# Deeper software pipelining of the quantised feed-forward phase: buffer rotation and engine order

A Trainium2 kernel in raw Bass, reviewed for correctness before it was run.

## The reference

~~~python
import numpy as np
import jax
import jax.numpy as jnp
def _softmax(x, axis=-1):
    return jax.nn.softmax(x, axis=axis)
def _gelu(x):
    return jax.nn.gelu(x, approximate=True)
def _silu(x):
    return jax.nn.silu(x)
def _sigmoid(x):
    return jax.nn.sigmoid(x)
def _layernorm(x, axis=-1, eps=1e-05):
    m = jnp.mean(x, axis=axis, keepdims=True)
    v = jnp.var(x, axis=axis, keepdims=True)
    return (x - m) / jnp.sqrt(v + eps)
def _scatter_add(tgt, idx, src, axis=0):
    return tgt.at[idx].add(src)
def _segment_sum(src, seg, n):
    return jax.ops.segment_sum(src, seg, n)
kernel_name = 'mk_seq_preln_d1_jaxref_r2_d8caa2'
def setup_inputs(seed: int=0):
    np.random.seed(seed)
    _w = jnp.asarray
    def _L0_attn_setup():
        import jax, jax.numpy as jnp
        import numpy as np
        EMBED_DIM = 512
        NUM_HEADS = 16
        HEAD_DIM = EMBED_DIM // NUM_HEADS
        FEATURE_EPS = 1e-06
        DEN_EPS = 1e-06
        key = jax.random.key(seed)
        k_x, k_qw, k_qb, k_ow, k_ob = jax.random.split(key, 5)
        b, l = (2, 1024)
        x = jax.random.normal(k_x, (b, l, EMBED_DIM), dtype=jnp.float32)
        s = 1.0 / np.sqrt(EMBED_DIM)
        qkv_w = jax.random.uniform(k_qw, (3 * EMBED_DIM, EMBED_DIM), minval=-s, maxval=s, dtype=jnp.float32)
        qkv_b = jax.random.uniform(k_qb, (3 * EMBED_DIM,), minval=-s, maxval=s, dtype=jnp.float32)
        out_w = jax.random.uniform(k_ow, (EMBED_DIM, EMBED_DIM), minval=-s, maxval=s, dtype=jnp.float32)
        out_b = jax.random.uniform(k_ob, (EMBED_DIM,), minval=-s, maxval=s, dtype=jnp.float32)
        return {'x': x, 'qkv_w': qkv_w, 'qkv_b': qkv_b, 'out_w': out_w, 'out_b': out_b}
    _L0_attn_in = _L0_attn_setup()
    def _L0_ffn_setup():
        import jax, jax.numpy as jnp
        import numpy as np
        EPS = 1e-05
        key = jax.random.key(seed)
        kx, kw, kb = jax.random.split(key, 3)
        B, S, K, N = (8, 4096, 512, 512)
        x = jax.random.normal(kx, (B, S, K), dtype=jnp.float32)
        W = jax.random.normal(kw, (N, K), dtype=jnp.float32) * 0.02
        weight_scale = jnp.maximum(jnp.max(jnp.abs(W), axis=1, keepdims=True) / 127.0, EPS)
        weight_int8 = jnp.clip(jnp.round(W / weight_scale), -128, 127).astype(jnp.int8)
        bias = jax.random.normal(kb, (N,), dtype=jnp.float32) * 0.01
        return {'x': x, 'weight_int8': weight_int8, 'weight_scale': weight_scale, 'bias': bias}
    _L0_ffn_in = _L0_ffn_setup()
    _d = {'L0_attn_x': _L0_attn_in['x'], 'L0_attn_qkv_w': _L0_attn_in['qkv_w'], 'L0_attn_qkv_b': _L0_attn_in['qkv_b'], 'L0_attn_out_w': _L0_attn_in['out_w'], 'L0_attn_out_b': _L0_attn_in['out_b'], 'L0_ffn_weight_int8': _L0_ffn_in['weight_int8'], 'L0_ffn_weight_scale': _L0_ffn_in['weight_scale'], 'L0_ffn_bias': _L0_ffn_in['bias']}
    _x0 = _d['L0_attn_x']
    _d['L0_attn_x'] = jax.random.normal(jax.random.fold_in(jax.random.key(seed), 1), (8, 1024, 512), dtype=_x0.dtype)
    del _x0
    return _d
def reference(L0_attn_x, L0_attn_qkv_w, L0_attn_qkv_b, L0_attn_out_w, L0_attn_out_b, L0_ffn_weight_int8, L0_ffn_weight_scale, L0_ffn_bias):
    def _L0_attn_ref(x, qkv_w, qkv_b, out_w, out_b):
        import jax, jax.numpy as jnp
        import numpy as np
        EMBED_DIM = 512
        NUM_HEADS = 16
        HEAD_DIM = EMBED_DIM // NUM_HEADS
        FEATURE_EPS = 1e-06
        DEN_EPS = 1e-06
        b, l, e = x.shape
        qkv = (x @ qkv_w.T + qkv_b).reshape(b, l, 3, NUM_HEADS, HEAD_DIM)
        qkv = jnp.transpose(qkv, (2, 0, 3, 1, 4))
        q, k, v = (qkv[0], qkv[1], qkv[2])
        q = jax.nn.relu(q) + FEATURE_EPS
        k = jax.nn.relu(k) + FEATURE_EPS
        kv = jnp.cumsum(jnp.einsum('bhld,bhle->bhlde', k, v), axis=2)
        k_cum = jnp.cumsum(k, axis=2)
        num = jnp.einsum('bhld,bhlde->bhle', q, kv)
        den = jnp.maximum(jnp.einsum('bhld,bhld->bhl', q, k_cum)[..., None], DEN_EPS)
        out = num / den
        out = jnp.transpose(out, (0, 2, 1, 3)).reshape(b, l, e)
        return out @ out_w.T + out_b
    def _L0_ffn_ref(x, weight_int8, weight_scale, bias):
        import jax, jax.numpy as jnp
        import numpy as np
        EPS = 1e-05
        B, S, K = x.shape
        x2 = x.reshape(-1, K)
        x_scale = jnp.maximum(jnp.abs(x2).max() / 127.0, EPS)
        x_int8 = jnp.clip(jnp.round(x2 / x_scale), -128, 127).astype(jnp.int8)
        acc_i32 = jax.lax.dot_general(x_int8, weight_int8.T, dimension_numbers=(((1,), (0,)), ((), ())), preferred_element_type=jnp.int32)
        out = acc_i32.astype(jnp.float32) * x_scale * weight_scale.T
        out = out + bias
        return out.reshape(B, S, -1)
    x = L0_attn_x
    x = x + _L0_attn_ref(_layernorm(x, axis=-1), L0_attn_qkv_w, L0_attn_qkv_b, L0_attn_out_w, L0_attn_out_b)
    x = x + _L0_ffn_ref(_layernorm(x, axis=-1), L0_ffn_weight_int8, L0_ffn_weight_scale, L0_ffn_bias)
    return x
_drawn_inputs = setup_inputs
def setup_inputs(seed=0):
    import zlib
    import numpy as np
    out = dict(_drawn_inputs(seed))
    spreads = {}
    factors = {'L0_attn_qkv_b': 3.677, 'L0_ffn_bias': 6.282}
    for name, (base, spread) in spreads.items():
        noise = np.random.default_rng([zlib.crc32(name.encode()), seed]).standard_normal(out[name].shape)
        drawn = base * np.exp(spread * noise) if base else spread * noise
        out[name] = jnp.asarray(drawn.astype(out[name].dtype))
    for name, factor in factors.items():
        out[name] = (out[name] * factor).astype(out[name].dtype)
    return out
~~~

## The kernel before

This version passed the check below.

Parts that the change does not touch are left out, as marked.

~~~python
from contextlib import ExitStack
import numpy as np
import concourse.bass as bass
from concourse import mybir
ALU = mybir.AluOpType
ACT = mybir.ActivationFunctionType
AX = mybir.AxisListType
F32 = mybir.dt.float32
F32R = mybir.dt.float32r
BF16 = mybir.dt.bfloat16
I8 = mybir.dt.int8
I32 = mybir.dt.int32
P = 128
LN_EPS = 1e-05
FEATURE_EPS = 1e-06
DEN_EPS = 1e-06
SCALE_EPS = 1e-05
INT8_MAX = 127.0
ROUND_MAGIC = 12582912.0
def build(nc, x, qkv_wt, qk_b, v_b, out_wt, out_b, ffn_wt, ffn_scale, ffn_bias, out):
    B, L, E = x.shape
    HEADS = 16
    D = E // HEADS
    EC = E // P
    CHUNK = P
    CB = L // CHUNK
    GROUP = 2
    GT = GROUP * CHUNK
    N = B * CB
    HG = HEADS // 4
    QK = 2 * HG
    VW = D + 1
    HB = HEADS // 2
    AHEAD = 2 * GROUP
    LN_STEPS = 5
    x_t = x.rearrange("b (c p) e -> (b c) p e", p=P)
    out_t = out.rearrange("b (c p) e -> (b c) p e", p=P)
    x1_spill = nc.dram_tensor("x1_spill", (N, P, E), F32, kind="Internal").ap()
    def tile_of(dram, n):
        return dram[n] if isinstance(n, int) else dram[bass.ds(n, 1)].rearrange("a p e -> (a p) e")
    with ExitStack() as top:
        def sem(name):
            return top.enter_context(nc.semaphore(name))
        def buf(stack, name, shape, dt=F32):
            return stack.enter_context(nc.sbuf_tensor(name, shape, dt))
# ... lines 46 to 99 left out
        def batches(eng, body):
            body(0, True, False)
            with eng.Fori(1, B - 1) as b:
                body(b, False, False)
            body(B - 1, False, True)
        with ExitStack() as one:
            w_hi = buf(one, "w_hi", [P, EC, 3 * E], F32R)
# ... lines 107 to 140 left out
            def bank(name, shape):
                return one.enter_context(nc.psum_tensor(name, shape, F32))
# ... lines 143 to 147 left out
            UNITS = [[("xt", 0)] + [("qk", i) for i in range(6)],
# ... lines 149 to 151 left out
            assert len(order) % 2 == 0
            block = one.enter_context(nc.Block())
            @block.sync
            def _(sp):
# ... lines 156 to 170 left out
                def store_x1(b, c):
                    sp.wait_ge(x1_ready, upto(b, c))
                    sp.dma_start(tile_of(x1_spill, b * CB + c), xs[:, c % CB, :]).then_inc(x1_stored[c % CB], 16)
                def body(b, first, last):
                    for c in range(CB):
                        if first and c == 0:
                            continue
                        store_x1(b, c - 1)
                        if last and c > 0:
                            continue
                        p = (c - 1) % CB
# ... lines 182 to 188 left out
            @block.gpsimd
            def _(pool):
                pool.memset(ident[:, :], 0.0).then_inc(pool_consts, 1)
                pool.memset(state[:, :, :, :], 0.0).then_inc(pool_consts, 1)
                pool.memset(v1[:, :, :, :, :], 1.0).then_inc(pool_consts, 1)
                pool.wait_ge(pool_consts, 3)
                pool.affine_select(out=ident[:, :], in_=ident[:, :], compare_op=ALU.not_equal, fill=1.0,
                                   base=0, pattern=[[-1, P]], channel_multiplier=1).then_inc(pool_consts, 1)
                def add_bias(b, c):
                    pool.wait_ge(xn_ready, upto(b, c))
                    pool.tensor_tensor(xs[:, c % CB, :], xs[:, c % CB, :], o_bias[:, :], ALU.add).then_inc(xb_ready, 1)
                pool.wait_ge(consts_loaded[2], 16)
                for c in range(AHEAD):
                    add_bias(0, c)
                def body(b, first, last):
                    for c in range(CB):
                        for r in range(4):
                            pool.wait_ge(sc_copied, upto(b, c, 4, r + 1))
                            pool.nop(nofuse=True)
                            pool.affine_select(out=am[:, r, :, :], in_=am[:, r, :, :], compare_op=ALU.is_ge,
                                               fill=0.0, base=0, pattern=[[0, HG], [1, CHUNK]],
                                               channel_multiplier=-1).then_inc(masked, 1)
                            if r == 1 and not (last and c >= CB - AHEAD):
                                add_bias(b, c + AHEAD)
                batches(pool, body)
            @block.tensor
            def _(pe):
# ... lines 216 to 228 left out
                def transpose_x(b, c):
                    dst = take_bank(b, "xt", c, 0)
                    pe.wait_ge(xn_ready, upto(b, c))
                    for i in range(EC):
                        mm = pe.transpose(dst[:, i * P:(i + 1) * P], xn[:, c % GROUP, i * P:(i + 1) * P], ident[:, :])
                    mm.then_inc(xt_ready, 1)
                def project_qk(b, g, i):
                    f = ((i + HG) % QK) * P
# ... lines 237 to 240 left out
                    for n, (k, wp, xp) in enumerate(terms):
                        mm = pe.matmul(dst[:, 0:GT], wp[:, k, f:f + P], xp[:, g % 2, k, :],
                                       start=(n == 0), stop=(n == len(terms) - 1))
                    mm.then_inc(qk_ready, 1)
                def project_v(b, g, j):
                    dst = take_bank(b, "v", GROUP * g + j, j)
                    terms = [(k, wp, xp) for k in range(EC) for wp, xp in ((w_hi, xt_hi), (w_lo, xt_hi), (w_hi, xt_lo))]
                    for n, (k, wp, xp) in enumerate(terms):
                        mm = pe.matmul(dst, xp[:, g % 2, k, j * P:(j + 1) * P], wp[:, k, 2 * E:3 * E],
                                       start=(n == 0), stop=(n == len(terms) - 1))
                    mm.then_inc(v_ready, 1)
                def project(b, g, u):
                    (project_qk if u[0] == "qk" else project_v)(b, g, u[1])
                def place(c):
                    return (c // GROUP) % 2, slice(c % GROUP * P, (c % GROUP + 1) * P)
                def scores(b, c, r, first):
# ... lines 257 to 261 left out
                    for g in range(HG):
                        mm = pe.matmul(sc[:, r % 2, g, :], k_t[D * r:D * (r + 1), par, g, at],
                                       q_t[D * r:D * (r + 1), par, g, at], start=True, stop=True)
                    mm.then_inc(sc_ready, 1)
                def transpose_attn(b, c):
                    pe.wait_ge(attn_ready, upto(b, c, 2))
                    if c % CB < CB - 1:
                        pe.wait_ge(kn_copied, upto_inner(b, c))
                    for i in range(EC):
                        mm = pe.transpose(misc[:, i * P:(i + 1) * P],
                                          attn[:, 4 * i:4 * i + 4, :].rearrange("p h d -> p (h d)"), ident[:, :])
                    mm.then_inc(at_ready, 1)
                def project_out(b, c):
                    pe.wait_ge(at_lo_done, upto(b, c))
                    terms = [(k, wp, xp) for k in range(EC) for wp, xp in ((wo_hi, at_hi), (wo_lo, at_hi), (wo_hi, at_lo))]
                    for n, (k, wp, xp) in enumerate(terms):
                        mm = pe.matmul(misc[:, :], xp[:, k, :], wp[:, k, :], start=(n == 0), stop=(n == len(terms) - 1))
                    mm.then_inc(op_ready, 1)
                def transpose_keys(b, c, first):
                    par, at = place(c)
                    if not (first and c == 0):
                        pe.wait_ge(x1_ready, upto(b, c - 1))
                    for g in range(HG):
                        mm = pe.transpose(misc[:, g * P:(g + 1) * P], k_t[:, par, g, at], ident[:, :])
                    mm.then_inc(kn_ready, 1)
                def outputs(b, c, half, first):
                    par, at = place(c)
                    if not (first and c == 0):
                        pe.wait_ge(attn_ready, upto(b, c - 1, 2, half + 1))
                    if half == 0:
                        pe.wait_ge(v_done, upto(b, c))
                        pe.wait_ge(masked, upto(b, c, 4))
                    clear = True
                    if c > 0:
                        pe.wait_ge(s_updated, upto_inner(b, c - 1, 2, half + 1))
                        for i in range(2):
                            g = 2 * half + i
                            pe.matmul(o[:, half, i * 4 * VW:(i + 1) * 4 * VW], q_t[:, par, g, at],
                                      state[:, g, :, :].rearrange("p h w -> p (h w)"),
                                      start=clear, stop=False, skip_group_check=True)
                            clear = False
                    for n in range(HB):
                        h = half * HB + n
                        mm = pe.matmul(o[:, half, n * VW:(n + 1) * VW], am[:, h % 4, h // 4, :], v1[:, par, c % GROUP, h, :],
                                       start=clear, stop=(n == HB - 1), skip_group_check=True)
                        clear = False
                    mm.then_inc(o_ready, 1)
                def keys_values(b, c, half, first):
                    par, _at = place(c)
# ... lines 311 to 314 left out
                    for i in range(2):
                        g = 2 * half + i
                        mm = pe.matmul(st[:, i * 4 * VW:(i + 1) * 4 * VW], kn[:, g, :],
                                       v1[:, par, c % GROUP, 4 * g:4 * g + 4, :].rearrange("p h w -> p (h w)"),
                                       start=True, stop=True)
                    mm.then_inc(st_ready, 1)
                pe.wait_ge(pool_consts, 4)
                for c in range(GROUP):
# ... lines 323 to 327 left out
                for c in range(GROUP, AHEAD):
                    transpose_x(0, c)
                def body(b, first, last):
                    if not first:
                        last_user[:] = [("v", j, j) for j in range(2)]
                    for c in range(CB):
                        g = c // GROUP + 1
                        todo = [] if last and g >= CB // GROUP else UNITS[c % GROUP][1:]
                        def projections(n):
                            for u in todo[:n]:
                                project(b, g, u)
                            del todo[:n]
                        todo = list(todo)
                        if not (last and c >= CB - AHEAD):
                            transpose_x(b, c + AHEAD)
                        scores(b, c, 0, first)
# ... lines 344 to 368 left out
            def _(act):
                consts = [(qk_bias[:, :], qk_b),
                          (v_bias[:, :], v_b.partition_broadcast(P)),
                          (o_bias[:, :], out_b.partition_broadcast(P)),
                          (dq_row[:, :], ffn_scale.rearrange("n a -> (n a)").partition_broadcast(P)),
                          (fb_row[:, :], ffn_bias.partition_broadcast(P)),
                          (ffn_i8[:, :, :], ffn_wt.rearrange("(c p) n -> p c n", p=P))]
                for s, (dst, src) in zip(consts_loaded, consts):
# ... lines 377 to 408 left out
                act.wait_ge(consts_loaded[5], 16)
                act.activation(ffn_w[:, :, :], ffn_i8[:, :, :].bitcast(I8), ACT.Copy).then_inc(ffn_w_ready, 1)
                act.wait_ge(pool_consts, 4)
                act.activation(ident_bf[:, :], ident[:, :], ACT.Copy).then_inc(ffn_w_ready, 1)
                def body(b, first, last):
                    for c in range(CB):
                        if not (last and c >= CB - AHEAD):
                            split_x(b, c + AHEAD)
                        copy_scores(b, c, 0, first)
# ... lines 418 to 422 left out
                        if c < CB - 1:
                            act.wait_ge(kn_ready, upto_inner(b, c))
                            act.activation(kn[:, :, :], misc[:, :].rearrange("p (g n) -> p g n", g=HG),
                                           ACT.Copy).then_inc(kn_copied, 1)
                        if c % GROUP == 1 and not (last and c // GROUP + 3 >= CB // GROUP):
                            ln_root(b, c // GROUP + 3)
                batches(act, body)
                split_attn(B - 1, CB - 1)
            @block.vector
            def _(dve):
                def ln_moments(b, g, first):
# ... lines 434 to 437 left out
                    for j in range(GROUP):
                        dve.wait_ge(ln_stats, upto(b, GROUP * g + j))
                        dve.nop(nofuse=True)
                        dve.bn_aggr(mv[:, j, :], stats[:, j, :]).then_inc(ln_mv, 1)
                    dve.wait_ge(ln_mv, upto(b, GROUP * g + 1))
                    dve.tensor_scalar(ve[:, :], mv[:, :, 1], LN_EPS, None, ALU.add).then_inc(ln_var, 1)
                def ln_normalise(b, g):
                    n = b * (CB // GROUP) + g
                    dve.wait_ge(ln_sqrt, n + 1)
                    dve.reciprocal(r0[:, :], sq[:, :]).then_inc(ln_step, 1)
                    dve.wait_ge(ln_step, n * LN_STEPS + 1)
                    dve.tensor_tensor(t0[:, :], r0[:, :], r0[:, :], ALU.mult).then_inc(ln_step, 1)
                    dve.wait_ge(ln_step, n * LN_STEPS + 2)
                    dve.tensor_tensor(t1[:, :], t0[:, :], ve[:, :], ALU.mult).then_inc(ln_step, 1)
                    dve.wait_ge(ln_step, n * LN_STEPS + 3)
                    dve.tensor_scalar(t2[:, :], t1[:, :], -0.5, 1.5, ALU.mult, ALU.add).then_inc(ln_step, 1)
                    dve.wait_ge(ln_step, n * LN_STEPS + 4)
                    dve.tensor_tensor(rstd[:, :], r0[:, :], t2[:, :], ALU.mult).then_inc(ln_step, 1)
                    dve.wait_ge(ln_step, n * LN_STEPS + 5)
                    for j in range(GROUP):
# ... lines 458 to 460 left out
                        dve.tensor_scalar(xn[:, j, :], xs[:, c % CB, :], mv[:, j, 0:1], rstd[:, j:j + 1],
                                          ALU.subtract, ALU.mult).then_inc(xn_ready, 1)
                def split_x(b, c):
                    par, at = (c // GROUP) % 2, slice(c % GROUP * P, (c % GROUP + 1) * P)
                    dve.wait_ge(xt_hi_done, upto(b, c))
                    dve.tensor_tensor(xt_lo[:, par, :, at], unit[:, unit_bank[("xt", c % GROUP)], :].rearrange("p (c n) -> p c n", c=EC),
                                      xt_hi[:, par, :, at].bitcast(F32), ALU.subtract).then_inc(xt_lo_done, 1)
                def finish_projection(b, g, u):
                    kind, i = u
                    if kind == "qk":
                        f = (i + HG) % QK
                        dve.wait_ge(qk_ready, upto(b, GROUP * g, QK // GROUP, i + 1))
                        dve.tensor_scalar((k_t if i < HG else q_t)[:, g % 2, i % HG, :], unit[:, unit_bank[u], 0:GT],
                                          qk_bias_eps[:, f:f + 1], FEATURE_EPS, ALU.add, ALU.max).then_inc(qk_done, 1)
                    else:
                        dve.wait_ge(v_ready, upto(b, GROUP * g + i))
                        dve.tensor_tensor(v1[:, g % 2, i, :, 0:D], unit[:, unit_bank[u], :].rearrange("p (h d) -> p h d", h=HEADS),
                                          v_bias[:, :].rearrange("p (h d) -> p h d", h=HEADS), ALU.add).then_inc(v_done, 1)
                def split_attn(b, c):
                    dve.wait_ge(at_hi_done, upto(b, c))
                    dve.tensor_tensor(at_lo[:, :, :], misc[:, :].rearrange("p (c n) -> p c n", c=EC),
                                      at_hi[:, :, :].bitcast(F32), ALU.subtract).then_inc(at_lo_done, 1)
                def residual(b, c):
                    dve.wait_ge(op_ready, upto(b, c))
                    dve.wait_ge(xb_ready, upto(b, c))
                    dve.tensor_tensor(xs[:, c % CB, :], misc[:, :], xs[:, c % CB, :], ALU.add).then_inc(x1_ready, 1)
                def x1_moments(b, c):
                    p = c % CB
# ... lines 489 to 505 left out
                def normalise(b, c, half, first):
# ... lines 507 to 509 left out
                    dve.tensor_tensor(attn[:, half * HB:(half + 1) * HB, :],
                                      o[:, half, 0:HB * VW].rearrange("p (h w) -> p h w", w=VW)[:, :, 0:D],
                                      rden[:, half, :].unsqueeze(2).to_broadcast([P, HB, D]), ALU.mult).then_inc(attn_ready, 1)
                def add_to_state(b, c, half):
                    dve.wait_ge(st_ready, upto_inner(b, c, 2, half + 1))
                    if c > 0:
                        dve.wait_ge(s_updated, upto_inner(b, c - 1, 2, half + 1))
                    for r in range(4):
# ... lines 518 to 521 left out
                        else:
                            ins = dve.tensor_tensor(own, new, own, ALU.add)
                    ins.then_inc(s_updated, 1)
                ln_moments(0, 0, True)
                ln_normalise(0, 0)
                dve.wait_ge(consts_loaded[0], 16)
                dve.tensor_scalar(qk_bias_eps[:, :], qk_bias[:, :], FEATURE_EPS, None, ALU.add).then_inc(bias_ready, 1)
                for c in range(GROUP):
                    split_x(0, c)
                for i in range(EC):
                    dve.wait_ge(w_hi_done, i + 1)
                    dve.tensor_tensor(w_lo[:, i, :], stage[:, i % 2, :], w_hi[:, i, :].bitcast(F32), ALU.subtract
                                      ).then_inc(w_lo_done, 1)
                ln_moments(0, 1, True)
                ln_normalise(0, 1)
                for h in range(2):
                    dve.wait_ge(w_hi_done, EC + h + 1)
                    dve.tensor_tensor(wo_lo[:, 2 * h:2 * h + 2, :], stage[:, h, 0:2 * E].rearrange("p (c n) -> p c n", c=2),
                                      wo_hi[:, 2 * h:2 * h + 2, :].bitcast(F32), ALU.subtract).then_inc(w_lo_done, 1)
                dve.wait_ge(bias_ready, 1)
                dve.wait_ge(consts_loaded[1], 16)
                dve.wait_ge(pool_consts, 4)
                for j in range(GROUP):
                    for u in UNITS[j][1:]:
                        finish_projection(0, 0, u)
                ln_moments(0, 2, True)
                for c in range(GROUP, AHEAD):
                    split_x(0, c)
                ln_normalise(0, 2)
                def body(b, first, last):
                    for c in range(CB):
                        g = c // GROUP + 1
                        todo = [] if last and g >= CB // GROUP else list(UNITS[c % GROUP][1:])
                        def projections(n):
                            for u in todo[:n]:
                                finish_projection(b, g, u)
                            del todo[:n]
                        next_ln = c % GROUP == 1 and not (last and g + 2 >= CB // GROUP)
                        if not (last and c >= CB - AHEAD):
                            split_x(b, c + AHEAD)
                        if not (first and c == 0):
# ... lines 563 to 570 left out
                            ln_normalise(b, g + 2)
                        if not (first and c == 0):
                            x1_moments(b, c - 1)
                            if c == 0:
                                keep_stats(b - 1)
                        den_max(b, c, 0)
                        den_reciprocal(b, c, 0)
                        if c % GROUP == 0:
                            projections(1)
                        normalise(b, c, 0, first)
                        den_max(b, c, 1)
                        den_reciprocal(b, c, 1)
                        normalise(b, c, 1, first)
                        if c < CB - 1:
                            add_to_state(b, c, 0)
                        projections(1)
                        if c < CB - 1:
                            add_to_state(b, c, 1)
                        projections(len(todo))
                batches(dve, body)
                split_attn(B - 1, CB - 1)
                residual(B - 1, CB - 1)
                x1_moments(B - 1, CB - 1)
                keep_stats(B - 1)
        with ExitStack() as two:
            RING = CB
            ve_all = buf(two, "ve_all", [P, N])
            sq_all = buf(two, "sq_all", [P, N])
            r0_all = buf(two, "r0_all", [P, N])
            t0_all = buf(two, "t0_all", [P, N])
            t1_all = buf(two, "t1_all", [P, N])
            t2_all = buf(two, "t2_all", [P, N])
            rstd_all = buf(two, "rstd_all", [P, N])
            above = buf(two, "above", [P, N])
            below = buf(two, "below", [P, N])
            far = buf(two, "far", [P, N])
            absmax = buf(two, "absmax", [P, N])
            row_max = buf(two, "row_max", [P, 1])
            all_max = buf(two, "all_max", [P, 1])
            x_scale = buf(two, "x_scale", [P, 1])
            inv_scale = buf(two, "inv_scale", [P, 1])
            affine = buf(two, "affine", [P, B, 2, CB])
            cur = buf(two, "cur", [P, 2, CB])
            dq = buf(two, "dq", [P, E])
            x1 = buf(two, "x1", [P, RING, E])
            x1b = buf(two, "x1b", [P, 2, E])
            u = buf(two, "u", [P, 2, E])
            xq = buf(two, "xq", [P, 2, E], BF16)
            xq_t = buf(two, "xq_t", [P, 2, EC, P], BF16)
            y = buf(two, "y", [P, 2, E])
            res = buf(two, "res", [P, 4, E])
            tp = [two.enter_context(nc.psum_tensor(f"tp{i}", [P, 2 * EC, P], BF16)) for i in range(2)]
            acc = [two.enter_context(nc.psum_tensor(f"acc{i}", [P, E], F32)) for i in range(2)]
            x1_loaded = [sem(f"x1_loaded{i}") for i in range(RING)]
            res_stored = [sem(f"res_stored{i}") for i in range(4)]
            step2 = sem("step2")
            root_ready = sem("root_ready")
            all_max_ready = sem("all_max_ready")
            row_max_ready = sem("row_max_ready")
            affine_ready = sem("affine_ready")
            dq_ready = sem("dq_ready")
            cur_ready = sem("cur_ready")
            u_ready = sem("u_ready")
            xq_ready = sem("xq_ready")
            tp_ready = sem("tp_ready")
            xq_t_ready = sem("xq_t_ready")
            acc_ready = sem("acc_ready")
            y_ready = sem("y_ready")
            x1b_ready = sem("x1b_ready")
            res_ready = sem("res_ready")
            block2 = two.enter_context(nc.Block())
            def rounds(eng, body):
                body(0, True, False)
                with eng.Fori(1, B - 1) as i:
                    body(i, False, False)
                body(B - 1, False, True)
            LEAD = RING - 2
            @block2.sync
            def _(sp):
                for t in range(LEAD):
                    sp.dma_start(x1[:, t, :], x1_spill[t]).then_inc(x1_loaded[t], 16)
                def body(i, first, last):
                    for t in range(RING):
                        if not (last and t + LEAD >= RING):
                            p = (t + LEAD) % RING
                            if not (first and t + LEAD < RING):
                                sp.wait_ge(x1b_ready, upto(i, t + LEAD - RING))
                                sp.wait_ge(u_ready, upto(i, t + LEAD - RING))
                            sp.dma_start(x1[:, p, :], tile_of(x1_spill, i * RING + (t + LEAD))).then_inc(x1_loaded[p], 16)
                        sp.wait_ge(res_ready, upto(i, t))
                        sp.dma_start(tile_of(out_t, i * RING + t), res[:, t % 4, :]).then_inc(res_stored[t % 4], 16)
                rounds(sp, body)
                for s in res_stored:
                    sp.wait_ge(s, 16 * (N // 4))
            @block2.gpsimd
            def _(pool):
                pool.wait_ge(row_max_ready, 1)
                pool.partition_all_reduce(all_max[:, :], row_max[:, :], P, bass.bass_isa.ReduceOp.max).then_inc(all_max_ready, 1)
                def body(i, first, last):
                    for t in range(RING):
                        pool.wait_ge(x1_loaded[t], (i + 1) * 16)
                        if not (first and t < 2):
                            pool.wait_ge(res_ready, upto(i, t - 2))
                        pool.tensor_tensor(x1b[:, t % 2, :], x1[:, t, :], fb_row[:, :], ALU.add).then_inc(x1b_ready, 1)
                rounds(pool, body)
            @block2.tensor
            def _(pe):
                def transpose(i, t, first):
                    pe.wait_ge(xq_ready, upto(i, t))
                    if not (first and t < 2):
                        pe.wait_ge(xq_t_ready, upto(i, t - 2))
                    for k in range(EC):
                        mm = pe.transpose(tp[t % 2][:, k, :], xq[:, t % 2, k * P:(k + 1) * P], ident_bf[:, :])
                    mm.then_inc(tp_ready, 1)
                def multiply(i, t, first):
                    pe.wait_ge(xq_t_ready, upto(i, t))
                    if not (first and t < 2):
                        pe.wait_ge(y_ready, upto(i, t - 2))
                    for k in range(EC):
                        mm = pe.matmul(acc[t % 2][:, :], xq_t[:, t % 2, k, :], ffn_w[:, k, :], start=(k == 0), stop=(k == EC - 1))
                    mm.then_inc(acc_ready, 1)
                pe.wait_ge(ffn_w_ready, 2)
                transpose(0, 0, True)
                def body(i, first, last):
                    for t in range(RING):
                        if not (last and t == RING - 1):
                            transpose(i, t + 1, first)
                        multiply(i, t, first)
                rounds(pe, body)
            @block2.scalar
            def _(act):
                act.wait_ge(step2, 1)
                act.activation(sq_all[:, :], ve_all[:, :], ACT.Sqrt).then_inc(root_ready, 1)
                act.wait_ge(affine_ready, 2)
                def fetch(i, first):
                    if not first:
                        act.wait_ge(u_ready, upto(i, -1))
                    src = affine[:, i] if isinstance(i, int) else affine[:, bass.ds(i, 1)].rearrange("p a s c -> p (a s) c")
                    act.activation(cur[:, :, :], src, ACT.Copy).then_inc(cur_ready, 1)
                    act.wait_ge(cur_ready, i + 1)
                def scale_tile(i, t, first):
                    act.wait_ge(x1_loaded[t], (i + 1) * 16)
                    if not (first and t < 2):
                        act.wait_ge(xq_ready, upto(i, t - 2))
                    act.activation(u[:, t % 2, :], x1[:, t, :], ACT.Identity, bias=cur[:, 1, t:t + 1],
                                   scale=cur[:, 0, t:t + 1]).then_inc(u_ready, 1)
                def copy_transposed(i, t, first):
                    act.wait_ge(tp_ready, upto(i, t))
                    if not (first and t < 2):
                        act.wait_ge(acc_ready, upto(i, t - 2))
                    act.activation(xq_t[:, t % 2, :, :], tp[t % 2][:, 0:EC, :], ACT.Copy).then_inc(xq_t_ready, 1)
                def body(i, first, last):
                    fetch(i, first)
                    for t in range(RING):
                        scale_tile(i, t, first)
                        if not (first and t == 0):
                            copy_transposed(i, t - 1, first)
                rounds(act, body)
                copy_transposed(B - 1, RING - 1, False)
            @block2.vector
            def _(dve):
                def col(k):
                    return all_stats[:, :, :, k].rearrange("p b c -> p (b c)")
                n = [0]
                def after():
                    dve.wait_ge(step2, n[0])
                def step(ins):
                    n[0] += 1
                    ins.then_inc(step2, 1)
                dve.wait_ge(batch_stats, B)
                step(dve.tensor_scalar(ve_all[:, :], col(1), LN_EPS, None, ALU.add))
                step(dve.tensor_tensor(above[:, :], col(2), col(0), ALU.subtract))
                step(dve.tensor_tensor(below[:, :], col(0), col(3), ALU.subtract))
                after()
                step(dve.tensor_tensor(far[:, :], above[:, :], below[:, :], ALU.max))
                dve.wait_ge(root_ready, 1)
                step(dve.reciprocal(r0_all[:, :], sq_all[:, :]))
                after()
                step(dve.tensor_tensor(t0_all[:, :], r0_all[:, :], r0_all[:, :], ALU.mult))
                after()
                step(dve.tensor_tensor(t1_all[:, :], t0_all[:, :], ve_all[:, :], ALU.mult))
                after()
                step(dve.tensor_scalar(t2_all[:, :], t1_all[:, :], -0.5, 1.5, ALU.mult, ALU.add))
                after()
                step(dve.tensor_tensor(rstd_all[:, :], r0_all[:, :], t2_all[:, :], ALU.mult))
                after()
                step(dve.tensor_tensor(absmax[:, :], far[:, :], rstd_all[:, :], ALU.mult))
                after()
                dve.tensor_reduce(row_max[:, :], absmax[:, :], AX.X, ALU.max).then_inc(row_max_ready, 1)
                dve.wait_ge(all_max_ready, 1)
                step(dve.tensor_scalar(x_scale[:, :], all_max[:, :], 1.0 / INT8_MAX, SCALE_EPS, ALU.mult, ALU.max))
                after()
                step(dve.reciprocal(inv_scale[:, :], x_scale[:, :]))
                after()
                scale_of = affine[:, :, 0, :]
                dve.tensor_scalar(scale_of, rstd_all[:, :].rearrange("p (b c) -> p b c", b=B), inv_scale[:, 0:1], None,
                                  ALU.mult).then_inc(affine_ready, 1)
                dve.wait_ge(affine_ready, 1)
                dve.scalar_tensor_tensor(out=affine[:, :, 1, :], in0=all_stats[:, :, :, 0], scalar=-1.0, in1=scale_of,
                                         op0=ALU.mult, op1=ALU.mult).then_inc(affine_ready, 1)
                dve.tensor_scalar(dq[:, :], dq_row[:, :], x_scale[:, 0:1], None, ALU.mult).then_inc(dq_ready, 1)
                def quantise(i, t, first):
                    dve.wait_ge(u_ready, upto(i, t))
                    if not (first and t < 2):
                        dve.wait_ge(tp_ready, upto(i, t - 2))
                    dve.tensor_scalar(xq[:, t % 2, :], u[:, t % 2, :], ROUND_MAGIC, ROUND_MAGIC, ALU.add, ALU.subtract
                                      ).then_inc(xq_ready, 1)
                def finish(i, t, first):
                    dve.wait_ge(acc_ready, upto(i, t))
                    dve.tensor_tensor(y[:, t % 2, :], acc[t % 2][:, :], dq[:, :], ALU.mult).then_inc(y_ready, 1)
                def add_residual(i, t, first):
                    dve.wait_ge(y_ready, upto(i, t))
                    dve.wait_ge(x1b_ready, upto(i, t))
                    if not (first and t < 4):
                        dve.wait_ge(res_stored[t % 4], (i * 2 + t // 4) * 16)
                    dve.tensor_tensor(res[:, t % 4, :], y[:, t % 2, :], x1b[:, t % 2, :], ALU.add).then_inc(res_ready, 1)
                dve.wait_ge(dq_ready, 1)
                quantise(0, 0, True)
                def body(i, first, last):
                    for t in range(RING):
                        if not (first and t == 0):
                            finish(i, t - 1, first)
                        if not (last and t == RING - 1):
                            quantise(i, t + 1, first)
                        if not (first and t == 0):
                            add_residual(i, t - 1, first)
                rounds(dve, body)
                finish(B - 1, RING - 1, False)
                add_residual(B - 1, RING - 1, False)
def kernel(L0_attn_x, L0_attn_qkv_w, L0_attn_qkv_b, L0_attn_out_w, L0_attn_out_b, L0_ffn_weight_int8,
           L0_ffn_weight_scale, L0_ffn_bias):
    import concourse.bacc as bacc
    from concourse.bass_utils import run_bass_kernel_spmd
    nc = bacc.Bacc("TRN2", target_bir_lowering=False, num_devices=1)
    E = L0_attn_x.shape[-1]
    arrays = {
        "x": L0_attn_x,
        "qkv_wt": np.asarray(L0_attn_qkv_w).T,
        "qk_b": np.asarray(L0_attn_qkv_b)[:2 * E].reshape(-1, P).T,
        "v_b": np.asarray(L0_attn_qkv_b)[2 * E:],
        "out_wt": np.asarray(L0_attn_out_w).T,
        "out_b": L0_attn_out_b,
        "ffn_wt": np.ascontiguousarray(np.asarray(L0_ffn_weight_int8).T).view(np.int32),
        "ffn_scale": L0_ffn_weight_scale,
        "ffn_bias": L0_ffn_bias,
    }
    arrays = {name: np.ascontiguousarray(a) for name, a in arrays.items()}
    ins = [nc.dram_tensor(name, a.shape, mybir.dt.from_np(a.dtype), kind="ExternalInput").ap() for name, a in arrays.items()]
    out = nc.dram_tensor("out", arrays["x"].shape, F32, kind="ExternalOutput").ap()
    build(nc, *ins, out)
    r = run_bass_kernel_spmd(nc, [arrays], core_ids=[0])
    return r.results[0]["out"]
~~~

## The change

The second phase takes each 128-row tile through scaling, rounding, transposition, the int8-weight matmul, dequantisation and the residual add. The change gives `x1b`, `u`, `xq` and `acc` four slots in place of two, and staggers the engine loops. PE multiplies one tile behind its transpose, ACT copies transposes two tiles behind its scaling, and DVE dequantises two tiles and adds the residual three tiles behind its rounding. Each engine should then find its inputs ready instead of waiting on a round trip for the same tile, while the arithmetic stays the same.

~~~diff
--- before.py
+++ after.py
@@ -612,16 +612,16 @@
             affine = buf(two, "affine", [P, B, 2, CB])
             cur = buf(two, "cur", [P, 2, CB])
             dq = buf(two, "dq", [P, E])
             x1 = buf(two, "x1", [P, RING, E])
-            x1b = buf(two, "x1b", [P, 2, E])
-            u = buf(two, "u", [P, 2, E])
-            xq = buf(two, "xq", [P, 2, E], BF16)
+            x1b = buf(two, "x1b", [P, 4, E])
+            u = buf(two, "u", [P, 4, E])
+            xq = buf(two, "xq", [P, 4, E], BF16)
             xq_t = buf(two, "xq_t", [P, 2, EC, P], BF16)
             y = buf(two, "y", [P, 2, E])
             res = buf(two, "res", [P, 4, E])
             tp = [two.enter_context(nc.psum_tensor(f"tp{i}", [P, 2 * EC, P], BF16)) for i in range(2)]
-            acc = [two.enter_context(nc.psum_tensor(f"acc{i}", [P, E], F32)) for i in range(2)]
+            acc = [two.enter_context(nc.psum_tensor(f"acc{i}", [P, E], F32)) for i in range(4)]
             x1_loaded = [sem(f"x1_loaded{i}") for i in range(RING)]
             res_stored = [sem(f"res_stored{i}") for i in range(4)]
             step2 = sem("step2")
             root_ready = sem("root_ready")
@@ -668,36 +668,36 @@
                 pool.partition_all_reduce(all_max[:, :], row_max[:, :], P, bass.bass_isa.ReduceOp.max).then_inc(all_max_ready, 1)
                 def body(i, first, last):
                     for t in range(RING):
                         pool.wait_ge(x1_loaded[t], (i + 1) * 16)
-                        if not (first and t < 2):
-                            pool.wait_ge(res_ready, upto(i, t - 2))
-                        pool.tensor_tensor(x1b[:, t % 2, :], x1[:, t, :], fb_row[:, :], ALU.add).then_inc(x1b_ready, 1)
+                        if not (first and t < 4):
+                            pool.wait_ge(res_ready, upto(i, t - 4))
+                        pool.tensor_tensor(x1b[:, t % 4, :], x1[:, t, :], fb_row[:, :], ALU.add).then_inc(x1b_ready, 1)
                 rounds(pool, body)
             @block2.tensor
             def _(pe):
                 def transpose(i, t, first):
                     pe.wait_ge(xq_ready, upto(i, t))
                     if not (first and t < 2):
                         pe.wait_ge(xq_t_ready, upto(i, t - 2))
                     for k in range(EC):
-                        mm = pe.transpose(tp[t % 2][:, k, :], xq[:, t % 2, k * P:(k + 1) * P], ident_bf[:, :])
+                        mm = pe.transpose(tp[t % 2][:, k, :], xq[:, t % 4, k * P:(k + 1) * P], ident_bf[:, :])
                     mm.then_inc(tp_ready, 1)
                 def multiply(i, t, first):
                     pe.wait_ge(xq_t_ready, upto(i, t))
-                    if not (first and t < 2):
-                        pe.wait_ge(y_ready, upto(i, t - 2))
+                    if not (first and t < 4):
+                        pe.wait_ge(y_ready, upto(i, t - 4))
                     for k in range(EC):
-                        mm = pe.matmul(acc[t % 2][:, :], xq_t[:, t % 2, k, :], ffn_w[:, k, :], start=(k == 0), stop=(k == EC - 1))
+                        mm = pe.matmul(acc[t % 4][:, :], xq_t[:, t % 2, k, :], ffn_w[:, k, :], start=(k == 0), stop=(k == EC - 1))
                     mm.then_inc(acc_ready, 1)
                 pe.wait_ge(ffn_w_ready, 2)
-                transpose(0, 0, True)
                 def body(i, first, last):
                     for t in range(RING):
-                        if not (last and t == RING - 1):
-                            transpose(i, t + 1, first)
-                        multiply(i, t, first)
+                        transpose(i, t, first)
+                        if not (first and t == 0):
+                            multiply(i, t - 1, first)
                 rounds(pe, body)
+                multiply(B - 1, RING - 1, False)
             @block2.scalar
             def _(act):
                 act.wait_ge(step2, 1)
                 act.activation(sq_all[:, :], ve_all[:, :], ACT.Sqrt).then_inc(root_ready, 1)
@@ -709,11 +709,11 @@
                     act.activation(cur[:, :, :], src, ACT.Copy).then_inc(cur_ready, 1)
                     act.wait_ge(cur_ready, i + 1)
                 def scale_tile(i, t, first):
                     act.wait_ge(x1_loaded[t], (i + 1) * 16)
-                    if not (first and t < 2):
-                        act.wait_ge(xq_ready, upto(i, t - 2))
-                    act.activation(u[:, t % 2, :], x1[:, t, :], ACT.Identity, bias=cur[:, 1, t:t + 1],
+                    if not (first and t < 4):
+                        act.wait_ge(xq_ready, upto(i, t - 4))
+                    act.activation(u[:, t % 4, :], x1[:, t, :], ACT.Identity, bias=cur[:, 1, t:t + 1],
                                    scale=cur[:, 0, t:t + 1]).then_inc(u_ready, 1)
                 def copy_transposed(i, t, first):
                     act.wait_ge(tp_ready, upto(i, t))
                     if not (first and t < 2):
@@ -722,12 +722,13 @@
                 def body(i, first, last):
                     fetch(i, first)
                     for t in range(RING):
                         scale_tile(i, t, first)
-                        if not (first and t == 0):
-                            copy_transposed(i, t - 1, first)
+                        if not (first and t < 2):
+                            copy_transposed(i, t - 2, first)
                 rounds(act, body)
-                copy_transposed(B - 1, RING - 1, False)
+                for t in range(RING - 2, RING):
+                    copy_transposed(B - 1, t, False)
             @block2.vector
             def _(dve):
                 def col(k):
                     return all_stats[:, :, :, k].rearrange("p b c -> p (b c)")
@@ -770,34 +771,35 @@
                                          op0=ALU.mult, op1=ALU.mult).then_inc(affine_ready, 1)
                 dve.tensor_scalar(dq[:, :], dq_row[:, :], x_scale[:, 0:1], None, ALU.mult).then_inc(dq_ready, 1)
                 def quantise(i, t, first):
                     dve.wait_ge(u_ready, upto(i, t))
-                    if not (first and t < 2):
-                        dve.wait_ge(tp_ready, upto(i, t - 2))
-                    dve.tensor_scalar(xq[:, t % 2, :], u[:, t % 2, :], ROUND_MAGIC, ROUND_MAGIC, ALU.add, ALU.subtract
+                    if not (first and t < 4):
+                        dve.wait_ge(tp_ready, upto(i, t - 4))
+                    dve.tensor_scalar(xq[:, t % 4, :], u[:, t % 4, :], ROUND_MAGIC, ROUND_MAGIC, ALU.add, ALU.subtract
                                       ).then_inc(xq_ready, 1)
-                def finish(i, t, first):
+                def scale_back(i, t):
                     dve.wait_ge(acc_ready, upto(i, t))
-                    dve.tensor_tensor(y[:, t % 2, :], acc[t % 2][:, :], dq[:, :], ALU.mult).then_inc(y_ready, 1)
+                    dve.tensor_tensor(y[:, t % 2, :], acc[t % 4][:, :], dq[:, :], ALU.mult).then_inc(y_ready, 1)
                 def add_residual(i, t, first):
                     dve.wait_ge(y_ready, upto(i, t))
                     dve.wait_ge(x1b_ready, upto(i, t))
                     if not (first and t < 4):
                         dve.wait_ge(res_stored[t % 4], (i * 2 + t // 4) * 16)
-                    dve.tensor_tensor(res[:, t % 4, :], y[:, t % 2, :], x1b[:, t % 2, :], ALU.add).then_inc(res_ready, 1)
+                    dve.tensor_tensor(res[:, t % 4, :], y[:, t % 2, :], x1b[:, t % 4, :], ALU.add).then_inc(res_ready, 1)
                 dve.wait_ge(dq_ready, 1)
-                quantise(0, 0, True)
+                BACK = 2
                 def body(i, first, last):
                     for t in range(RING):
-                        if not (first and t == 0):
-                            finish(i, t - 1, first)
-                        if not (last and t == RING - 1):
-                            quantise(i, t + 1, first)
-                        if not (first and t == 0):
-                            add_residual(i, t - 1, first)
+                        quantise(i, t, first)
+                        if not (first and t < BACK):
+                            scale_back(i, t - BACK)
+                        if not (first and t < BACK + 1):
+                            add_residual(i, t - BACK - 1, first)
                 rounds(dve, body)
-                finish(B - 1, RING - 1, False)
-                add_residual(B - 1, RING - 1, False)
+                for t in range(RING - BACK, RING + 1):
+                    if t < RING:
+                        scale_back(B - 1, t)
+                    add_residual(B - 1, t - 1, False)
 def kernel(L0_attn_x, L0_attn_qkv_w, L0_attn_qkv_b, L0_attn_out_w, L0_attn_out_b, L0_ffn_weight_int8,
            L0_ffn_weight_scale, L0_ffn_bias):
     import concourse.bacc as bacc
     from concourse.bass_utils import run_bass_kernel_spmd
~~~

## The check

The check is the build for the chip, then a run in the instruction-level simulator with its race detector on. The run must end, and the outputs must be finite and agree with the reference within bounds. The ways it can end:

A. it passes
B. a data race: two accesses to the same memory (SBUF, PSUM or DRAM) that nothing orders, a PSUM bank conflict among them
C. a semaphore race: a wait that different increments can meet, or an increment or clear that is not ordered with a wait and can change what the wait sees
D. deadlock or hang: instructions wait on each other for ever, whether the build finds the cycle, the simulator stops, or the run times out
E. NaN or inf turns up in an output or on the way
F. wrong values: finite, but they differ from the reference by more than the check allows
G. a read of memory that was never written or still holds another tile's data, or an access out of bounds
H. the build refuses the kernel: no space, an operand or instruction that the hardware rules do not allow, or a check of the builder such as low-precision accumulation
I. the chip stops the program with an error

## The review, before the run

Write n = 8i + t for the tile number. `upto(i, t)` is read as n + 1, as its existing uses imply.

**Cross-engine buffers**
- `u[n%4]`: ACT waits `xq_ready, upto(i, t - 4)`, so quantise(n-4) has read the slot. Safe.
- `xq[n%4]`: DVE waits `tp_ready, upto(i, t - 4)`, and PE reads after `xq_ready`. Safe.
- `tp[n%2]`: PE waits `xq_t_ready` for n-2. Safe.
- `xq_t[n%2]`: ACT waits `acc_ready` for n-2, so multiply(n-2) is finished. Safe.
- `acc[n%4]`: PE waits `y_ready, upto(i, t - 4)`, and DVE reads after `acc_ready`. No bank is shared by a reader and a writer.
- `x1b[n%4]`: Pool waits `res_ready, upto(i, t - 4)`. Safe.
- `res[n%4]`: the wait is `(i * 2 + t // 4) * 16`. At t = -3 it gives (2i-1)*16 on slot 1. The earlier user is tile 8(i-1)+1, whose store brings that semaphore to (2i-1)*16. Correct.
- `x1` ring: SP's waits are unchanged and still cover both readers.

**Indices, counts and drains**
- Negative t wraps correctly: -1%4 = 3, -2%2 = 0, -3%4 = 1.
- PE runs multiply 0..62 in the loop and 63 after it. ACT copies 0..61, then 62 and 63.
- DVE ends its loop at scale_back(61) and add_residual(60). The tail gives scale_back 62, 63 and add_residual 61, 62, 63. Every counter reaches 64.

**Deadlock**
- scale_back(n-2) needs multiply(n-2), which needs copy_transposed(n-2) in ACT step n. That step needs xq(n-4) and load n.
- SP issues load n after res_ready(n-7), which DVE produces in step n-4. Every dependency points backwards, so there is no cycle.

**Space, semaphores, numerics**
- PSUM uses two `tp` and four `acc` banks out of eight, after phase one's stack has closed. SBUF grows by about 10 KiB per partition.
- Each compute counter has a single incrementing engine. The arithmetic is unchanged.

**Least trusted: `y`, still `[P, 2, E]`**

`y` is written and read only by DVE. The new order in DVE step m is quantise(m), scale_back(m-2), add_residual(m-3). Around one slot this gives:
- step k+1: quantise(k+1), scale_back(k-1), add_residual(k-2), which reads `y[k%2]`
- step k+2: quantise(k+2), scale_back(k), which writes `y[k%2]`

Something would have to show add_residual(k-2) complete before scale_back(k) writes. The candidate waits are:
- quantise(k+2) waits `u_ready`. That leads to load k+2, issued after res_ready(k-5), and to xq_ready(k-2).
- quantise(k+2) also waits tp_ready(k-2).
- scale_back(k) waits `acc_ready`. PE's multiply(k) follows transpose(k+1), so it proves quantise(k+1), which comes before add_residual(k-2). It also proves only y_ready(k-4).
- No wait on `res_ready` covers k-2.

The write after read therefore rests on program order alone.

The old order did not. There add_residual(t) waited for `y_ready` from finish(t), which DVE issued after add_residual(t-1). In-order completion thus proved the read finished before finish(t+1) wrote. A third `y` slot would also have closed it, since acc_ready(k) proves quantise(k+1), which follows add_residual(k-3).

The kernel elsewhere guards this same kind of hazard. `fetch` has ACT wait on its own `u_ready, upto(i, -1)` before it rewrites `cur`, which its own `scale_tile` reads. That suggests same-engine program order does not count as ordering. An in-order engine would probably still give correct numbers, so the exposure is to the race detector. If the detector accepts same-engine write after read, this version passes.

The `y` read after write is covered by `dve.wait_ge(y_ready, upto(i, t))`, and the write after write by the same wait in add_residual(k-2).

Chances: A 0.35, B 0.56, C 0.01, D 0.02, E 0.01, F 0.02, G 0.01, H 0.01, I 0.01.

Forecast: B

## The result

The version failed with a data race.

~~~text
RaceCondition: Single-core race (core 0)
WRITE(y) without proper synchronization with prior op READ(y) which is DVE instruction #2022, but this WRITE is only synchronized with DVE instructions through #2020.
Prior Instruction I-7734 : DVE TensorTensor wait:S[x1b_ready]>=1 out=[dt.float32@res_set:[[2048, 128], [1, 512]]] in=[dt.float32@y_set:[[1024, 128], [1, 512]], dt.float32@x1b_set:[[2048, 128], [1, 512]]] op=AluOpType.add  update:S[res_ready]++1
Current Instruction I-7739 : DVE TensorTensor wait:S[acc_ready]>=3 out=[dt.float32@y_set:[[1024, 128], [1, 512]]] in=[dt.float32@acc2_set:[[512, 128], [1, 512]], dt.float32@dq_set:[[512, 128], [1, 512]]] op=AluOpType.mult  update:S[y_ready]++1
~~~

## The repair

A later version passed the same check. Against the failing version:

~~~diff
--- before.py
+++ after.py
@@ -611,19 +611,19 @@
             inv_scale = buf(two, "inv_scale", [P, 1])
             affine = buf(two, "affine", [P, B, 2, CB])
             cur = buf(two, "cur", [P, 2, CB])
             dq = buf(two, "dq", [P, E])
             x1 = buf(two, "x1", [P, RING, E])
             x1b = buf(two, "x1b", [P, 4, E])
             u = buf(two, "u", [P, 4, E])
             xq = buf(two, "xq", [P, 4, E], BF16)
             xq_t = buf(two, "xq_t", [P, 2, EC, P], BF16)
-            y = buf(two, "y", [P, 2, E])
+            y = buf(two, "y", [P, 4, E])
             res = buf(two, "res", [P, 4, E])
             tp = [two.enter_context(nc.psum_tensor(f"tp{i}", [P, 2 * EC, P], BF16)) for i in range(2)]
             acc = [two.enter_context(nc.psum_tensor(f"acc{i}", [P, E], F32)) for i in range(4)]
             x1_loaded = [sem(f"x1_loaded{i}") for i in range(RING)]
             res_stored = [sem(f"res_stored{i}") for i in range(4)]
             step2 = sem("step2")
             root_ready = sem("root_ready")
             all_max_ready = sem("all_max_ready")
             row_max_ready = sem("row_max_ready")
@@ -770,40 +770,42 @@
                 dve.scalar_tensor_tensor(out=affine[:, :, 1, :], in0=all_stats[:, :, :, 0], scalar=-1.0, in1=scale_of,
                                          op0=ALU.mult, op1=ALU.mult).then_inc(affine_ready, 1)
                 dve.tensor_scalar(dq[:, :], dq_row[:, :], x_scale[:, 0:1], None, ALU.mult).then_inc(dq_ready, 1)
                 def quantise(i, t, first):
                     dve.wait_ge(u_ready, upto(i, t))
                     if not (first and t < 4):
                         dve.wait_ge(tp_ready, upto(i, t - 4))
                     dve.tensor_scalar(xq[:, t % 4, :], u[:, t % 4, :], ROUND_MAGIC, ROUND_MAGIC, ALU.add, ALU.subtract
                                       ).then_inc(xq_ready, 1)
-                def scale_back(i, t):
+                def scale_back(i, t, first):
                     dve.wait_ge(acc_ready, upto(i, t))
-                    dve.tensor_tensor(y[:, t % 2, :], acc[t % 4][:, :], dq[:, :], ALU.mult).then_inc(y_ready, 1)
+                    if not (first and t < 4):
+                        dve.wait_ge(res_ready, upto(i, t - 4))
+                    dve.tensor_tensor(y[:, t % 4, :], acc[t % 4][:, :], dq[:, :], ALU.mult).then_inc(y_ready, 1)
                 def add_residual(i, t, first):
                     dve.wait_ge(y_ready, upto(i, t))
                     dve.wait_ge(x1b_ready, upto(i, t))
                     if not (first and t < 4):
                         dve.wait_ge(res_stored[t % 4], (i * 2 + t // 4) * 16)
-                    dve.tensor_tensor(res[:, t % 4, :], y[:, t % 2, :], x1b[:, t % 4, :], ALU.add).then_inc(res_ready, 1)
+                    dve.tensor_tensor(res[:, t % 4, :], y[:, t % 4, :], x1b[:, t % 4, :], ALU.add).then_inc(res_ready, 1)
                 dve.wait_ge(dq_ready, 1)
                 BACK = 2
                 def body(i, first, last):
                     for t in range(RING):
                         quantise(i, t, first)
                         if not (first and t < BACK):
-                            scale_back(i, t - BACK)
+                            scale_back(i, t - BACK, first)
                         if not (first and t < BACK + 1):
                             add_residual(i, t - BACK - 1, first)
                 rounds(dve, body)
                 for t in range(RING - BACK, RING + 1):
                     if t < RING:
-                        scale_back(B - 1, t)
+                        scale_back(B - 1, t, False)
                     add_residual(B - 1, t - 1, False)
 def kernel(L0_attn_x, L0_attn_qkv_w, L0_attn_qkv_b, L0_attn_out_w, L0_attn_out_b, L0_ffn_weight_int8,
            L0_ffn_weight_scale, L0_ffn_bias):
     import concourse.bacc as bacc
     from concourse.bass_utils import run_bass_kernel_spmd
     nc = bacc.Bacc("TRN2", target_bir_lowering=False, num_devices=1)
     E = L0_attn_x.shape[-1]
     arrays = {
         "x": L0_attn_x,
~~~

## Which parts matter

Each of these was run through the same check:

- only the part of the repair at lines 620 to 620 (from `y = buf(two, "y", [P, 2, E])`) of the failing version: failed with a data race, as before
- only the part of the repair at lines 787 to 787 (from `dve.tensor_tensor(res[:, t % 4, :], y[:, t % 2, :], x1b[:, t % 4, :], `) of the failing version: was refused by the build ("IndexError: index 2 for dimension 1 is out of range [0, 2) for [128, 2, 512]. Note bass does not support negative indexing. /   line 797, in _: rounds(dve, body) /   line 643, in rounds: body(0, True, False)")
- the repair without its part at lines 620 to 620 (from `y = buf(two, "y", [P, 2, E])`) of the failing version: was refused by the build ("IndexError: index 2 for dimension 1 is out of range [0, 2) for [128, 2, 512]. Note bass does not support negative indexing. /   line 799, in _: rounds(dve, body) /   line 643, in rounds: body(0, True, False)")
- the repair without its part at lines 787 to 787 (from `dve.tensor_tensor(res[:, t % 4, :], y[:, t % 2, :], x1b[:, t % 4, :], `) of the failing version: failed with a data race, as before

## Why

**The fault.** `y` stayed `[P, 2, E]` while the vector engine's order changed around it. The new loop issues `quantise(i, t, first)`, then `scale_back(i, t - BACK)`, then `add_residual(i, t - BACK - 1, first)`, with `BACK = 2`. `scale_back` writes `y[:, t % 2, :]` and `add_residual` reads the same index.

**The tiles in the message.** All of this is in the first, unrolled trip.
- The prior read waits `x1b_ready>=1`, so it is `add_residual` for tile 0, reading slot 0.
- The write waits `acc_ready>=3` and reads `acc2_set`, so it is `scale_back` for tile 2, writing slot 0.

Step 3 issues quantise(3), scale_back(1), add_residual(0). Step 4 issues quantise(4), then scale_back(2).

**What the write has proved.**
- `acc_ready>=3` means multiply(2) is done. PE issued transpose(3) before it, and that waited for quantise(3).
- quantise(4) waits for `u_ready` and `tp_ready`. They prove no vector instruction later than quantise(1): in ACT's order scale_tile(4) follows copy_transposed(1), which waited for transpose(1), and load 4 is among the preloaded `LEAD` tiles.

The newest vector instruction known to be finished is therefore quantise(3), two compute instructions before add_residual(0). That agrees with "through #2020" against #2022 if waits take no number, which is not shown.

**Why the old order passed.** There, finish(t+1) rewrote the slot that add_residual(t-1) read. In between, add_residual(t) waited for `y_ready` from finish(t), which was issued after that read. Except at the last tile, `acc_ready` for t+1 also proved quantise(t+2), likewise issued after it. The new order lost both proofs.

**The repair.** `y` gets four slots, both accesses use `t % 4`, and `scale_back` waits `res_ready, upto(i, t - 4)`. Slot k%4 was last read by add_residual(k-4), and that read itself increments `res_ready`. The wait therefore orders the write after the read: a cure, not a way of silencing the check.

**What the runs of parts decide.**
- Line 620 alone still races, since both indices remain modulo 2.
- Line 787 alone, and the repair without line 620, are refused because index 2 lies outside two slots.
- The repair without line 787 still races. By count, add_residual(2) then reads slot 0 in step 5, and scale_back(4) rewrites slot 0 in step 6. Its `res_ready` wait covers tile 0 only, and `acc_ready` proves only quantise(5), which precedes that read. Tile 2's result would also lie in slot 2 while slot 0 was read.

Within this repair the larger buffer and the reader's new index are thus both needed, and by reading the writer's index is too.

**What is not settled.** No run removed only the `res_ready` wait. By count, `acc_ready` for tile k proves quantise(k+1), issued in step k+1, while add_residual(k-4) was issued in step k-1. For tile 63 it proves only quantise(63), issued in step 63, which still follows add_residual(59). The extra slots alone would then order it, and the wait would be spare (not run). Three slots would not do as the loop stands: 8 tiles a round is no multiple of 3, so `t % 3` gives tile 5 slot 2 when it is written and slot 0 when the next round reads it as t = -3, and for tile 63 quantise(63) precedes add_residual(60) (not run). Keeping two slots and waiting `res_ready, upto(i, t - 2)` in `scale_back` should also work, since that add_residual is issued earlier (not run).

The `first` argument of `scale_back` only serves to skip the wait on early tiles. The deeper `x1b`, `u`, `xq` and `acc` are untouched by the repair and passed in the later version.

## On a chip

For the reported pair, probably only the checker objects: quantise(4), a whole vector instruction, sits between the read and the write on one in-order engine, so the read has most likely finished. In the tail no vector instruction sits between: scale_back(62) directly follows add_residual(60), and scale_back(63) directly follows add_residual(61). The Trainium skill's page "VectorE: DVE Perf Modes" measures stale data for an unguarded same-engine read after write, and says that one intervening vector instruction removes it. It gives no measurement of a write after read, so nothing shown proves the chip safe.

## The review in hindsight

The review named the buffer, the hazard and the letter. The deciding step was to write the new issue order around one slot of `y`: add_residual(k-2) in step k+1, scale_back(k) in step k+2. It then asked what each wait proves. Its finding that `acc_ready(k)` "proves quantise(k+1), which comes before add_residual(k-2)" is the gap that the tool reports for k = 2.

It also compared the old order, which showed that the previous version had been ordered by a wait and not by luck. That proof was one of two, since the old `acc_ready` wait covered the read as well, except at the last tile.

The 0.35 left on a pass came from doubt whether the detector accepts same-engine program order. The wait in `fetch` on its own `u_ready` was the right evidence in the code. One small imprecision: the load wait on res_ready(k-5) does not exist for the preloaded tiles, which include load 4 in the failing case. Its remark that a third `y` slot would also have closed the gap does not hold for this loop, as shown under Why. Neither affects the forecast.

## What to carry to other kernels

When a loop's stages are moved further apart, count again the slots of every buffer between them, including one that a single engine both writes and reads. For each rewrite, find the wait or explicit drain that proves the last read finished; this detector does not accept issue order between two instructions of the vector engine. A wait used for another purpose may have carried that proof, and a reorder can lose it without touching the buffer. More slots help only if the writer's index and the reader's index both use them. Where the index is taken from the place in the round, check too that the slot count divides the round, and check the tail after the loop separately.
